# A change to a kernel

A Trainium2 kernel in raw Bass. Each change is traced through the code before it is run; then its result is given, and at the end why.

## The inputs

From the reference program:

~~~python
kernel_name = 'mk_rec_standalone_d1_rec_cafcfc'
_drawn_inputs = setup_inputs
def setup_inputs(seed: int = 0):
    np.random.seed(seed)
    _w = jnp.asarray
    def _rec_inputs():
        import jax
        import jax.numpy as jnp
        _rk = jax.random.key(seed)
        r_cin_inputs = 7.22013e-05 + 1.00017 * jax.random.normal(jax.random.fold_in(_rk, 1), (1024, 32, 64), jnp.float32)
        return r_cin_inputs
    r_cin_inputs = _rec_inputs()
    def _L0_rec_setup():
        import jax, jax.numpy as jnp
        import numpy as np
        FIELD = 32
        DIM = 64
        LAYER_SIZE = (128, 128)
        def _cin(x, weights, biases):
            B, F, D = x.shape
            hidden = x
            finals = []
            n_layers = len(weights)
            for i, (w, b) in enumerate(zip(weights, biases)):
                size = w.shape[0]
                z = jnp.einsum('bhd,bfd->bhfd', hidden, x).reshape(B, hidden.shape[1] * F, D)
                y = jnp.einsum('bcd,oc->bod', z, w) + b[None, :, None]
                y = jax.nn.relu(y)
                if i != n_layers - 1:
                    hidden, direct = (y[:, :size // 2, :], y[:, size // 2:, :])
                else:
                    direct = y
                finals.append(direct)
            return jnp.concatenate(finals, axis=1).sum(-1)
        key = jax.random.key(seed)
        ks = jax.random.split(key, 5)
        B = 4096
        x = jax.random.normal(ks[0], (B, FIELD, DIM), dtype=jnp.float32)
        field_nums = [FIELD]
        params = {}
        for i, size in enumerate(LAYER_SIZE):
            in_ch = field_nums[-1] * field_nums[0]
            fan = 1.0 / np.sqrt(in_ch)
            params[f'w{i}'] = jax.random.uniform(ks[1 + 2 * i % 4], (size, in_ch), minval=-fan, maxval=fan, dtype=jnp.float32)
            params[f'b{i}'] = jax.random.uniform(ks[2 + 2 * i % 4], (size,), minval=-fan, maxval=fan, dtype=jnp.float32)
            field_nums.append(size // 2)
        return {'cin_inputs': x, 'w0': params['w0'], 'b0': params['b0'], 'w1': params['w1'], 'b1': params['b1']}
    _L0_rec_all = _L0_rec_setup()
    _L0_rec_in = {k: v for k, v in _L0_rec_all.items() if k in ('w0', 'b0', 'w1', 'b1', )}
    del _L0_rec_all
    return {
        "r_cin_inputs": r_cin_inputs,
        "L0_rec_w0": _L0_rec_in["w0"],
        "L0_rec_b0": _L0_rec_in["b0"],
        "L0_rec_w1": _L0_rec_in["w1"],
        "L0_rec_b1": _L0_rec_in["b1"],
    }
def setup_inputs(seed=0):
    import zlib
    import numpy as np
    out = dict(_drawn_inputs(seed))
    spreads = {}
    factors = {}
    for name, (base, spread) in spreads.items():
        noise = np.random.default_rng([zlib.crc32(name.encode()), seed]).standard_normal(out[name].shape)
        drawn = base * np.exp(spread * noise) if base else spread * noise
        out[name] = jnp.asarray(drawn.astype(out[name].dtype))
    for name, factor in factors.items():
        out[name] = (out[name] * factor).astype(out[name].dtype)
    return out
~~~

## The kernel

This version passes the check below. Lines that stand in the diff are not repeated here, as marked.

~~~python
from contextlib import ExitStack
import concourse.bass as bass
from concourse import mybir
ALU = mybir.AluOpType
ACT = mybir.ActivationFunctionType
F32 = mybir.dt.float32
F32R = mybir.dt.float32r
AX_X = mybir.AxisListType.X
P = 128
QUAD = 32
BATCH, FIELD, DIM = 1024, 32, 64
SIZE = 128
HID = SIZE // 2
COLS = BATCH * DIM
BANK = 512
C = 2 * BANK
NCHUNK = COLS // C
BPC = C // DIM
CQ = C // 4
T1 = 4
# ... lines 21 to 54 stand in the diff
    eng.wait_ge(sem, value)
def build(nc, x2, w1a, w1b, wsq, w2, sel, bias, out_direct, out_top):
    with ExitStack() as ctx:
        def sb(name, shape, dt=F32):
            return ctx.enter_context(nc.sbuf_tensor(name, shape, dt))
        def ps(name, shape):
            return ctx.enter_context(nc.psum_tensor(name, shape, F32))
        def sem(name):
            return ctx.enter_context(nc.semaphore(name))
# ... lines 64 to 72 stand in the diff
        top = sb("top", [P, C])
        sum_direct = sb("sum_direct", [P, BATCH // 2])
        sum_top = sb("sum_top", [P, BATCH])
# ... lines 76 to 82 stand in the diff
        raw_w2 = x_rot[:, 1, 0:2, :].rearrange("p a (t o) -> p (a t) o", o=SIZE)
        raw_w1a = x_rot[:, 1, 2, 0:T1 * SIZE].rearrange("p (t o) -> p t o", o=SIZE)
        raw_w1b = x_rot[:, 1, 3, 0:T1 * SIZE].rearrange("p (t o) -> p t o", o=SIZE)
        raw_wsq = x_rot[:, 1, 4, 0:4 * SIZE].rearrange("p (g o) -> p g o", o=SIZE)
        raw_sel = x_rot[:, 1, 5, :].rearrange("p (t o) -> p t o", o=P)
        folded_w1 = x_rot[:, 1, 6, 0:T1 * SIZE].rearrange("p (t o) -> p t o", o=SIZE)
# ... lines 89 to 109 stand in the diff
        s_hidden = sem("s_hidden")
        s_direct = sem("s_direct")
        s_top = sem("s_top")
        s_red1 = sem("s_red1")
# ... lines 114 to 191 stand in the diff
            sp.dma_start(out_top, sum_top[:, :]).then_inc(s_out, 16)
# ... lines 193 to 239 stand in the diff
                    for g in range(4):
# ... lines 241 to 285 stand in the diff
                wait(act, s_red1, n)
                for half in range(2):
# ... lines 288 to 441 stand in the diff
    from concourse.bass_utils import run_bass_kernel_spmd
    x = np.asarray(r_cin_inputs)
    rows = np.ascontiguousarray(x.transpose(1, 0, 2)).reshape(FIELD, COLS)
    x2 = np.concatenate([rows, rows], axis=0)
    p = np.arange(P)
    q, i = p // QUAD, p % QUAD
    w0 = np.asarray(L0_rec_w0).reshape(SIZE, FIELD, FIELD)
    t1 = np.arange(1, T1 + 1)
    row_field = np.broadcast_to((i + 4 * q) % FIELD, (T1, P))
    rot_field = (i[None] + t1[:, None] + 8 * q[None]) % FIELD
    w1a = w0[:, row_field, rot_field].transpose(2, 1, 0)
    w1b = w0[:, rot_field, row_field].transpose(2, 1, 0).copy()
    w1b[3 * QUAD:, T1 - 1, :] = 0
    wsq = np.zeros((P, 4, SIZE), np.float32)
    wsq[p, q] = w0[:, i, i].T
    w1 = np.asarray(L0_rec_w1).reshape(SIZE, HID, FIELD)
    t2 = np.array(TILE2)
    w2 = w1[:, np.broadcast_to(p % HID, (T2, P)), (i[None] + t2[:, None] + 8 * q[None]) % FIELD]
    w2 = w2.transpose(2, 1, 0)
    sel = np.zeros((P, NCAST, P), np.float32)
    for m, t in enumerate(CAST):
        f = (i + t + 8 * q) % FIELD
        sel[f, m, p] = 1
        sel[QUAD + (f - 4) % FIELD, m, p] = 1
    bias = np.stack([np.asarray(L0_rec_b0), np.asarray(L0_rec_b1)], axis=1)
    arrays = {"x2": x2, "w1a": w1a, "w1b": w1b, "wsq": wsq, "w2": w2, "sel": sel, "bias": bias}
    arrays = {k: np.ascontiguousarray(v) for k, v in arrays.items()}
    nc = bacc.Bacc("TRN2", target_bir_lowering=False, num_devices=1)
    args = [nc.dram_tensor(k, v.shape, mybir.dt.from_np(v.dtype), kind="ExternalInput").ap()
            for k, v in arrays.items()]
    out_direct = nc.dram_tensor("out_direct", (P, BATCH // 2), F32, kind="ExternalOutput").ap()
    out_top = nc.dram_tensor("out_top", (P, BATCH), F32, kind="ExternalOutput").ap()
    build(nc, *args, out_direct, out_top)
    got = run_bass_kernel_spmd(nc, [arrays], core_ids=[0]).results[0]
    direct = np.asarray(got["out_direct"]).reshape(2, HID, NCHUNK, BPC // 2).transpose(2, 0, 3, 1)
    direct = direct.reshape(BATCH, HID)
    return np.ascontiguousarray(np.concatenate([direct, np.asarray(got["out_top"]).T], axis=1))
~~~

## The check

Each version is built for the chip and then run in the instruction-level simulator with its race detector on. The run must end, and the outputs must be finite and agree with the reference within bounds. A version can fail by a data race, a semaphore race, a deadlock, NaN or inf, wrong values, a read of memory that it has not written, or a refusal by the build. The simulator fills memory that was never written with NaN and refuses most reads of bytes that still belong to an earlier tile. The race detector takes semaphore waits and drains, with what follows from them, as order. Queue order serves between TensorE's matmuls and transposes, except in the row-tile case below; on another engine it does not order a compute instruction's write after an earlier compute instruction's read, whatever the distance. It also counts as data races, when nothing orders them, two engines on one PSUM bank and 32-partition quadrant, reads included; two matmuls from different row tiles of one tiling mode into one bank and quadrant; and two Pool instructions in which different Q7 cores both read or both write the same 16 partitions, the cores being counted from each operand's start partition. A wait on an engine's compute instruction covers its earlier compute instructions. Most reads of SBUF or PSUM bytes last written under another tensor's name are refused, padding included.

## Change 1, to the kernel above

~~~diff
--- before.py
+++ after.py
@@ -21,34 +21,62 @@
 T2 = HID * FIELD // P
 LOADED = 8
 NCAST = T2 - LOADED
-RING2, RING1 = 4, 2
+RING = 5
 CAST = [t for t in range(T2) if not 1 <= t <= LOADED]
 TILE2 = [m // 2 + 1 if m % 2 == 0 else CAST[m // 2] for m in range(T2)]
-POOL, DVE, NATIVE = "pool", "dve", "native"
-KIND1 = [POOL, POOL, POOL, POOL]
-KIND2 = [POOL, DVE, POOL, NATIVE, POOL, DVE, POOL, NATIVE,
-         POOL, DVE, POOL, NATIVE, POOL, DVE, POOL, NATIVE]
 L1_BEFORE = {0: 0, 2: 1, 4: 2, 6: 3}
 STEPS = []
 for _pos in range(T2):
     if _pos in L1_BEFORE:
         STEPS.append((1, L1_BEFORE[_pos]))
     STEPS.append((2, _pos))
-RELU2_AFTER, XS_AFTER, SQ_AFTER, RELU1_AFTER = 1, 2, 3, 13
-RED1_AFTER, RED2_AFTER = 2, 4
+STEPS1 = [s for s in STEPS if s[0] == 1]
+STEPS2 = [s for s in STEPS if s[0] == 2]
+KINDS = dict(zip(STEPS, "PVPPVPPVPPVPNPVPPVPN"))
+POOL, DVE, NATIVE, SPLIT, ANY = "P", "V", "N", "PV", "PVN"
+RELU2_AFTER, XS_AFTER, SQ_AFTER, RELU1_AFTER = 1, 2, 4, 14
+RED1_AFTER, RED2_AFTER = 2, 5
 SQ_BEFORE_L1 = 3
 SUB_LAG = 2
-CAST_AHEAD = 4
-def kind(step):
-    return (KIND1 if step[0] == 1 else KIND2)[step[1]]
-def split_before(step):
-    kinds = KIND1 if step[0] == 1 else KIND2
-    return sum(k != NATIVE for k in kinds[:step[1]])
-def subs_before(step, who):
-    kinds = KIND1 if step[0] == 1 else KIND2
-    return sum(k == who for k in kinds[:step[1]])
-NSPLIT1 = sum(k != NATIVE for k in KIND1)
-NSPLIT2 = sum(k != NATIVE for k in KIND2)
+LOW_LAG = 1
+CAST_AHEAD = 5
+class Round:
+    def __init__(self, r, parity, prev=None, layer1=True, layer2=True):
+        self.r, self.parity, self.prev = r, parity, prev
+        self.layer1, self.layer2 = layer1, layer2
+        self.steps = STEPS if layer1 and layer2 else STEPS1 if layer1 else STEPS2
+    def count(self, n, kinds=ANY):
+        here = sum(KINDS[s] in kinds for s in self.steps[:n])
+        if not self.layer2:
+            return here
+        return (sum(KINDS[s] in kinds for s in STEPS1)
+                + sum(KINDS[s] in kinds for s in STEPS) * self.r + here)
+    def slot(self, n):
+        return (n if not self.layer2 else len(STEPS1) + n) % RING
+    def back(self, n, k):
+        if n >= k:
+            return self, n - k
+        if self.prev is None:
+            return None
+        return self.prev.back(len(self.prev.steps) + n, k)
+assert len(STEPS) % RING == 0
+def rounds(eng, one_round, between=None):
+    first = Round(-1, 1, layer2=False)
+    one_round(first)
+    if between:
+        between()
+    second = Round(0, 0, first)
+    one_round(second)
+    one_round(Round(1, 1, second))
+    with eng.Fori(1, NCHUNK // 2 - 1) as pair:
+        even = Round(2 * pair, 0, Round(2 * pair - 1, 1))
+        one_round(even)
+        one_round(Round(2 * pair + 1, 1, even))
+    before = Round(NCHUNK - 2, 0, Round(NCHUNK - 3, 1))
+    one_round(before)
+    last = Round(NCHUNK - 1, 1, before, layer1=False)
+    one_round(last)
+    return last
 def wait(eng, sem, value):
     if isinstance(value, int) and value <= 0:
         return
@@ -64,9 +92,9 @@
         x_row = sb("x_row", [P, C])
         x_rot = sb("x_rot", [P, 2, LOADED, C])
         x_pack = sb("x_pack", [P, CQ])
+        xh_pack, xl_pack = sb("xh_pack", [P, CQ], F32R), sb("xl_pack", [P, CQ], F32R)
         x_parts = sb("x_parts", [P, 2, C], F32R)
-        z1, z1h, z1l = sb("z1", [P, RING1, C]), sb("z1h", [P, RING1, C], F32R), sb("z1l", [P, RING1, C], F32R)
-        z2, z2h, z2l = sb("z2", [P, RING2, C]), sb("z2h", [P, RING2, C], F32R), sb("z2l", [P, RING2, C], F32R)
+        z, zh, zl = sb("z", [P, RING, C]), sb("zh", [P, RING, C], F32R), sb("zl", [P, RING, C], F32R)
         sq, sqh, sql = sb("sq", [P, CQ]), sb("sqh", [P, CQ], F32R), sb("sql", [P, CQ], F32R)
         hidden = sb("hidden", [P, 2, C])
         direct = sb("direct", [P, C // 2])
@@ -76,7 +104,8 @@
         w1h, w1l = sb("w1h", [P, T1, SIZE], F32R), sb("w1l", [P, T1, SIZE], F32R)
         w2h, w2l = sb("w2h", [P, T2, SIZE], F32R), sb("w2l", [P, T2, SIZE], F32R)
         wqh, wql = sb("wqh", [P, 4, SIZE], F32R), sb("wql", [P, 4, SIZE], F32R)
-        natives = [p for p in range(T2) if KIND2[p] == NATIVE]
+        natives = [k for layer, k in STEPS2 if KINDS[layer, k] == NATIVE]
+        assert all(KINDS[s] != NATIVE for s in STEPS1)
         w2n = sb("w2n", [P, max(1, len(natives)), SIZE])
         select = sb("select", [P, NCAST, P], F32R)
         biases = sb("biases", [P, 2])
@@ -89,21 +118,26 @@
         y1 = ps("y1", [P, C])
         y2 = ps("y2", [P, C])
         cast = ps("cast", [P, 2, C])
-        s_weights = sem("s_weights")
+        s_weights1 = sem("s_weights1")
+        s_weights2 = sem("s_weights2")
         s_folded = sem("s_folded")
-        s_whigh = sem("s_whigh")
-        s_wready = sem("s_wready")
+        s_w1high = sem("s_w1high")
+        s_w1low = sem("s_w1low")
+        s_w2high = sem("s_w2high")
+        s_w2low = sem("s_w2low")
         s_row = sem("s_row")
         s_pack = sem("s_pack")
         s_rot = [[sem(f"s_rot{par}_{t}") for t in range(LOADED)] for par in range(2)]
+        s_zero = sem("s_zero")
         s_xh = sem("s_xh")
         s_xl = sem("s_xl")
+        s_parts = sem("s_parts")
         s_cast = sem("s_cast")
-        s_prod = {1: sem("s_prod1"), 2: sem("s_prod2")}
-        s_high = {1: sem("s_high1"), 2: sem("s_high2")}
-        s_low = {(1, POOL): sem("s_low1p"), (2, POOL): sem("s_low2p"),
-                 (1, DVE): sem("s_low1v"), (2, DVE): sem("s_low2v")}
-        s_mm = {1: sem("s_mm1"), 2: sem("s_mm2")}
+        s_prod = sem("s_prod")
+        s_high = sem("s_high")
+        s_low = {POOL: sem("s_low_pool"), DVE: sem("s_low_dve")}
+        s_mmhigh = sem("s_mmhigh")
+        s_mmlow = sem("s_mmlow")
         s_sq = sem("s_sq")
         s_sql = sem("s_sql")
         s_sqmm = sem("s_sqmm")
@@ -114,78 +148,79 @@
         s_red2 = sem("s_red2")
         s_out = sem("s_out")
         s_carry = sem("s_carry")
-        z = {1: z1, 2: z2}
-        zh = {1: z1h, 2: z2h}
-        zl = {1: z1l, 2: z2l}
-        ring = {1: RING1, 2: RING2}
-        tiles = {1: T1, 2: T2}
-        nsplit = {1: NSPLIT1, 2: NSPLIT2}
-        NWHIGH = 5
-        NWLOW = 3
-        def chunk_of(c, layer):
-            return c + 1 if layer == 1 else c
-        def steps_of(l1, l2):
-            return [s for s in STEPS if (l1 if s[0] == 1 else l2)]
-        def each_round(eng, one_round):
-            one_round(-1, 0, True, False)
-            one_round(0, 0, True, True)
-            one_round(1, 1, True, True)
-            with eng.Fori(1, NCHUNK // 2 - 1) as pair:
-                one_round(2 * pair, 0, True, True)
-                one_round(2 * pair + 1, 1, True, True)
-            one_round(NCHUNK - 2, 0, True, True)
-            one_round(NCHUNK - 1, 1, False, True)
-        def rot_source(t, col):
-            rows = x2[t:t + 1, bass.ds(col, C)]
-            return bass.AP(rows.tensor, rows.offset, [[8 * COLS, 4], [COLS, QUAD], [1, C]])
-        def row_source(col):
-            rows = x2[0:1, bass.ds(col, C)]
-            return bass.AP(rows.tensor, rows.offset, [[4 * COLS, 4], [COLS, QUAD], [1, C]])
-        def pack_source(col):
-            rows = x2[0:1, bass.ds(col, C)]
-            return bass.AP(rows.tensor, rows.offset, [[CQ, 4], [COLS, QUAD], [1, CQ]])
+        W1_HIGH, W2_HIGH = 2, 2 + len(natives)
+        def rows_of_x(col, quadrant_step, first, width):
+            at = x2[first:first + 1, bass.ds(col, C)]
+            return bass.AP(at.tensor, at.offset, [[quadrant_step, 4], [COLS, QUAD], [1, width]])
+        def subtract(eng, R, n):
+            who = KINDS[R.steps[n]]
+            eng.wait_ge(s_high, R.count(n + 1, SPLIT))
+            used = R.back(n, RING)
+            if used:
+                wait(eng, s_mmlow, used[0].count(used[1] + 1, SPLIT))
+            eng.tensor_tensor(zl[:, R.slot(n), :], z[:, R.slot(n), :], zh[:, R.slot(n), :].bitcast(F32),
+                              ALU.subtract).then_inc(s_low[who], 1)
         block = ctx.enter_context(nc.Block())
         @block.sync
         def _(sp):
-            def load_row(c):
-                sp.dma_start(x_row[:, :], row_source(c * C)).then_inc(s_row, 16)
-                sp.dma_start(x_pack[:, :], pack_source(c * C)).then_inc(s_pack, 16)
-            def load_rot(c, par, t):
-                sp.dma_start(x_rot[:, par, t - 1, :], rot_source(t, c * C)).then_inc(s_rot[par][t - 1], 16)
+            def load_row(n):
+                sp.dma_start(x_row[:, :], rows_of_x(n * C, 4 * COLS, 0, C)).then_inc(s_row, 16)
+            def load_pack(n):
+                sp.dma_start(x_pack[:, :], rows_of_x(n * C, CQ, 0, CQ)).then_inc(s_pack, 16)
+            def load_rot(n, par, t):
+                sp.dma_start(x_rot[:, par, t - 1, :], rows_of_x(n * C, 8 * COLS, t, C))\
+                  .then_inc(s_rot[par][t - 1], 16)
+            def unpack(n, par):
+                carry(s_xl, n + 1)
+                if not isinstance(n, int) or n >= 2:
+                    carry(s_cast, NCAST * (n - 1))
+                for quad, pack in enumerate((xh_pack, xl_pack)):
+                    for g in range(4):
+                        part = x_parts[quad * QUAD:(quad + 1) * QUAD, par, g * CQ:(g + 1) * CQ]
+                        sp.dma_start(part.bitcast(F32), pack[g * QUAD:(g + 1) * QUAD, :].bitcast(F32))\
+                          .then_inc(s_parts, 16)
+            def carry(sem, value):
+                sp.wait_ge(sem, value)
+                sp.sem_inc(s_carry, 1)
             load_row(0)
-            for t in range(1, T1 + 1):
+            load_rot(0, 0, 1)
+            sp.dma_start(raw_w1a, w1a).then_inc(s_weights1, 16)
+            sp.dma_start(raw_w1b, w1b).then_inc(s_weights1, 16)
+            load_pack(0)
+            sp.dma_start(raw_wsq, wsq).then_inc(s_weights1, 16)
+            sp.dma_start(biases[:, :], bias).then_inc(s_weights1, 16)
+            for t in range(2, T1 + 1):
                 load_rot(0, 0, t)
-            sp.dma_start(biases[:, :], bias).then_inc(s_weights, 16)
-            sp.dma_start(raw_w1a, w1a).then_inc(s_weights, 16)
-            sp.dma_start(raw_w1b, w1b).then_inc(s_weights, 16)
-            sp.dma_start(raw_wsq, wsq).then_inc(s_weights, 16)
-            sp.dma_start(raw_sel, sel).then_inc(s_weights, 16)
-            sp.dma_start(raw_w2, w2).then_inc(s_weights, 16)
+            sp.dma_start(raw_sel, sel).then_inc(s_weights2, 16)
+            sp.dma_start(raw_w2, w2).then_inc(s_weights2, 16)
+            sp.wait_ge(s_zero, 1)
+            unpack(0, 0)
             for t in range(T1 + 1, LOADED + 1):
                 load_rot(0, 0, t)
-            sp.wait_ge(s_wready, NWLOW)
-            sp.wait_ge(s_whigh, NWHIGH)
-            for t in range(1, LOADED + 1):
-                load_rot(1, 1, t)
-            def before_dma(sem, value):
-                sp.wait_ge(sem, value)
-                sp.sem_inc(s_carry, 1)
-            def one_round(c, par, l1, l2):
-                for layer, k in steps_of(l1, l2):
-                    if layer == 2 and k % 2 == 0:
-                        before_dma(s_prod[2], T2 * c + k + 1)
-                        load_rot(c + 2, par, TILE2[k])
-                    if layer == 1 and k == T1 - 1:
-                        before_dma(s_prod[1], T1 * (c + 2))
-                        before_dma(s_xl, c + 2)
-                        before_dma(s_sq, 2 * (c + 2))
-                        load_row(c + 2)
-            one_round(-1, 1, True, False)
-            one_round(0, 0, True, True)
-            one_round(1, 1, True, True)
-            with sp.Fori(1, NCHUNK // 2 - 1) as pair:
-                one_round(2 * pair, 0, True, True)
-                one_round(2 * pair + 1, 1, True, True)
+            def one_round(R):
+                for n, (layer, k) in enumerate(R.steps):
+                    if layer == 2 and k % 2 == 0 and R.layer1 and not is_late(R):
+                        carry(s_prod, R.count(n + 1))
+                        load_rot(R.r + 2, R.parity, TILE2[k])
+                    if n == SQ_AFTER + 1 and R.layer1 and R.layer2:
+                        unpack(R.r + 1, 1 - R.parity)
+                        if not is_late(R):
+                            carry(s_sq, 2 * (R.r + 2))
+                            load_pack(R.r + 2)
+                    if layer == 1 and k == T1 - 1 and not is_late(R):
+                        carry(s_prod, R.count(n + 1))
+                        load_row(R.r + 2)
+            def is_late(R):
+                return isinstance(R.r, int) and R.r + 2 >= NCHUNK
+            def second_chunk():
+                sp.wait_ge(s_w1low, 2)
+                sp.wait_ge(s_w2high, W2_HIGH)
+                sp.wait_ge(s_w2low, 1)
+                for t in range(1, LOADED + 1):
+                    load_rot(1, 1, t)
+                carry(s_sq, 2)
+                load_pack(1)
+            rounds(sp, one_round, second_chunk)
             sp.wait_ge(s_red1, NCHUNK)
             sp.dma_start(out_direct, sum_direct[:, :]).then_inc(s_out, 16)
             sp.wait_ge(s_red2, NCHUNK)
@@ -193,47 +228,50 @@
             sp.wait_ge(s_out, 32)
         @block.tensor
         def _(pe):
-            pe.wait_ge(s_whigh, NWHIGH)
-            pe.wait_ge(s_wready, NWLOW)
-            def spread(c, par, m):
+            def spread(R, k):
+                chunk, m = R.r, k // 2
                 if m == 0:
-                    wait(pe, s_xl, c + 1)
-                wait(pe, s_prod[2], T2 * c + 2 * m - 2)
+                    pe.wait_ge(s_parts, 8 * 16 * (chunk + 1))
+                Q, pos = (R, k - 4) if k >= 4 else (R.prev, T2 + k - 4)
+                if Q.layer2:
+                    pe.wait_ge(s_prod, Q.count(Q.steps.index((2, pos)) + 1))
                 for h in range(2):
                     mm = pe.matmul(cast[:, m % 2, h * BANK:(h + 1) * BANK], select[:, m, :],
-                                   x_parts[:, par, h * BANK:(h + 1) * BANK], start=True, stop=True)
+                                   x_parts[:, R.parity, h * BANK:(h + 1) * BANK], start=True, stop=True)
                 mm.then_inc(s_cast, 1)
-            def products(c, layer, k):
-                step, y = (layer, k), (y1 if layer == 1 else y2)
-                n = chunk_of(c, layer)
-                slot = k % ring[layer]
-                first, last = k == 0, k == tiles[layer] - 1
-                if first and layer == 1:
-                    wait(pe, s_hidden, 2 * n)
-                    wait(pe, s_direct, 2 * n)
-                if first and layer == 2:
-                    wait(pe, s_top, n)
-                if kind(step) == NATIVE:
-                    pe.wait_ge(s_prod[layer], tiles[layer] * n + k + 1)
+            def high_part(R, n):
+                step = layer, k = R.steps[n]
+                if k == 0 and layer == 1:
+                    wait(pe, s_hidden, 2 * (R.r + 1))
+                    wait(pe, s_direct, 2 * (R.r + 1))
+                if k == 0 and layer == 2:
+                    wait(pe, s_top, R.r)
+                if KINDS[step] == NATIVE:
+                    pe.wait_ge(s_prod, R.count(n + 1))
+                    y, last = (y2, k == T2 - 1)
                     for h in range(2):
                         mm = pe.matmul(y[:, h * BANK:(h + 1) * BANK], w2n[:, natives.index(k), :],
-                                       z[layer][:, slot, h * BANK:(h + 1) * BANK],
-                                       start=first, stop=last, skip_group_check=True)
-                    mm.then_inc(s_mm[layer], 1)
-                    return
-                wh, wl = (w1h, w1l) if layer == 1 else (w2h, w2l)
-                pe.wait_ge(s_high[layer], nsplit[layer] * n + split_before(step) + 1)
-                for w, part in ((wl, zh), (wh, zh), (wh, zl)):
-                    if part is zl:
-                        who = kind(step)
-                        kinds = KIND1 if layer == 1 else KIND2
-                        pe.wait_ge(s_low[layer, who], kinds.count(who) * n + subs_before(step, who) + 1)
-                    for h in range(2):
-                        mm = pe.matmul(y[:, h * BANK:(h + 1) * BANK], w[:, k, :],
-                                       part[layer][:, slot, h * BANK:(h + 1) * BANK],
-                                       start=first and w is wl, stop=last and part is zl,
-                                       skip_group_check=True)
-                mm.then_inc(s_mm[layer], 1)
+                                       z[:, R.slot(n), h * BANK:(h + 1) * BANK],
+                                       start=False, stop=last, skip_group_check=True)
+                else:
+                    y, wh, wl = (y1, w1h, w1l) if layer == 1 else (y2, w2h, w2l)
+                    pe.wait_ge(s_high, R.count(n + 1, SPLIT))
+                    for w in (wl, wh):
+                        for h in range(2):
+                            mm = pe.matmul(y[:, h * BANK:(h + 1) * BANK], w[:, k, :],
+                                           zh[:, R.slot(n), h * BANK:(h + 1) * BANK],
+                                           start=k == 0 and w is wl, stop=False, skip_group_check=True)
+                mm.then_inc(s_mmhigh, 1)
+            def low_part(R, n):
+                step = layer, k = R.steps[n]
+                y, wh = (y1, w1h) if layer == 1 else (y2, w2h)
+                pe.wait_ge(s_low[KINDS[step]], R.count(n + 1, KINDS[step]))
+                for h in range(2):
+                    mm = pe.matmul(y[:, h * BANK:(h + 1) * BANK], wh[:, k, :],
+                                   zl[:, R.slot(n), h * BANK:(h + 1) * BANK],
+                                   start=False, stop=k == (T1 if layer == 1 else T2) - 1,
+                                   skip_group_check=True)
+                mm.then_inc(s_mmlow, 1)
             def squares(n):
                 pe.wait_ge(s_sql, n + 1)
                 for w, part in ((wql, sqh), (wqh, sqh), (wqh, sql)):
@@ -241,45 +279,54 @@
                         mm = pe.matmul(y1[:, g * CQ:(g + 1) * CQ], w[:, g, :], part[:, :],
                                        start=False, stop=False, skip_group_check=True)
                 mm.then_inc(s_sqmm, 1)
-            def one_round(c, par, l1, l2):
-                for layer, k in steps_of(l1, l2):
-                    if layer == 2:
-                        m, odd = divmod(k + CAST_AHEAD, 2)
-                        if odd and m < NCAST:
-                            spread(c, par, m)
-                        elif odd and l1:
-                            spread(c + 1, 1 - par, m - NCAST)
-                    if layer == 1 and k == SQ_BEFORE_L1:
-                        squares(c + 1)
-                    products(c, layer, k)
-            one_round(-1, 1, True, False)
-            for m in range(CAST_AHEAD // 2):
-                spread(0, 0, m)
-            one_round(0, 0, True, True)
-            one_round(1, 1, True, True)
-            with pe.Fori(1, NCHUNK // 2 - 1) as pair:
-                one_round(2 * pair, 0, True, True)
-                one_round(2 * pair + 1, 1, True, True)
-            one_round(NCHUNK - 2, 0, True, True)
-            one_round(NCHUNK - 1, 1, False, True)
+            def selections(R, n):
+                at = n + CAST_AHEAD
+                if at >= len(R.steps):
+                    if not R.layer1:
+                        return
+                    nxt = next_round(R)
+                    at -= len(R.steps)
+                    if at < len(nxt.steps) and nxt.steps[at][0] == 2 and nxt.steps[at][1] % 2:
+                        spread(nxt, nxt.steps[at][1])
+                elif R.steps[at][0] == 2 and R.steps[at][1] % 2:
+                    spread(R, R.steps[at][1])
+            def next_round(R):
+                last = isinstance(R.r, int) and R.r == NCHUNK - 2
+                return Round(R.r + 1, 1 - R.parity, R, layer1=not last)
+            def one_round(R):
+                for n, step in enumerate(R.steps):
+                    if R.layer2:
+                        selections(R, n)
+                    if step == (1, SQ_BEFORE_L1):
+                        squares(R.r + 1)
+                    behind = R.back(n, LOW_LAG)
+                    behind = behind and KINDS[behind[0].steps[behind[1]]] != NATIVE and behind
+                    if behind and KINDS[step] == NATIVE:
+                        low_part(*behind)
+                    high_part(R, n)
+                    if behind and KINDS[step] != NATIVE:
+                        low_part(*behind)
+            def first_selections():
+                pe.wait_ge(s_w2high, W2_HIGH)
+                pe.wait_ge(s_w2low, 1)
+                first = Round(0, 0, Round(-1, 1, layer2=False))
+                for layer, k in first.steps[:CAST_AHEAD]:
+                    if layer == 2 and k % 2:
+                        spread(first, k)
+            pe.wait_ge(s_w1high, W1_HIGH)
+            pe.wait_ge(s_w1low, 2)
+            rounds(pe, one_round, first_selections)
         @block.scalar
         def _(act):
-            act.wait_ge(s_weights, 96)
-            act.activation(w2h[:, :, :], raw_w2, ACT.Copy).then_inc(s_whigh, 1)
-            act.activation(wqh[:, :, :], raw_wsq, ACT.Copy).then_inc(s_whigh, 1)
-            act.activation(select[:, :, :], raw_sel, ACT.Copy).then_inc(s_whigh, 1)
-            for n, p in enumerate(natives):
-                last = act.activation(w2n[:, n, :], raw_w2[:, p, :], ACT.Copy)
-            last.then_inc(s_whigh, 1)
-            act.wait_ge(s_folded, 2)
-            act.activation(w1h[:, :, :], folded_w1, ACT.Copy).then_inc(s_whigh, 1)
-            def relu_top(n):
-                act.wait_ge(s_mm[2], T2 * (n + 1))
-                wait(act, s_red2, n)
+            def relu_top(R):
+                act.wait_ge(s_mmhigh, R.count(len(R.steps)))
+                wait(act, s_red2, R.r)
                 act.activation(top[:, :], y2[:, :], ACT.Relu, bias=biases[:, 1:2]).then_inc(s_top, 1)
-            def relu_layer1(n, par):
-                act.wait_ge(s_mm[1], T1 * (n + 1))
-                wait(act, s_prod[2], T2 * (n - 1))
+            def relu_layer1(R):
+                n, par = R.r + 1, 1 - R.parity
+                act.wait_ge(s_mmlow, R.count(R.steps.index((1, T1 - 1)) + 1, SPLIT))
+                if R.prev is not None and R.layer2:
+                    act.wait_ge(s_prod, R.prev.count(len(R.prev.steps)))
                 for half in range(2):
                     act.activation(hidden[half * HID:(half + 1) * HID, par, :], y1[0:HID, :],
                                    ACT.Relu, bias=biases[0:HID, 0:1]).then_inc(s_hidden, 1)
@@ -288,154 +335,137 @@
                     act.activation(direct[half * HID:(half + 1) * HID, :],
                                    y1[HID:P, half * BANK:(half + 1) * BANK],
                                    ACT.Relu, bias=biases[HID:P, 0:1]).then_inc(s_direct, 1)
-            def split_x(n, par):
-                act.wait_ge(s_row, 16 * (n + 1))
-                wait(act, s_cast, NCAST * (n - 1))
-                act.activation(x_parts[:, par, :], x_row[:, :], ACT.Copy).then_inc(s_xh, 1)
+            def split_x(n):
+                act.wait_ge(s_pack, 16 * (n + 1))
+                wait(act, s_parts, 8 * 16 * n)
+                act.activation(xh_pack[:, :], x_pack[:, :], ACT.Copy).then_inc(s_xh, 1)
             def square(n):
                 act.wait_ge(s_pack, 16 * (n + 1))
                 wait(act, s_sqmm, n)
                 act.activation(sq[:, :], x_pack[:, :], ACT.Square).then_inc(s_sq, 1)
                 act.activation(sqh[:, :], x_pack[:, :], ACT.Square).then_inc(s_sq, 1)
-            def one_round(c, par, l1, l2):
-                for layer, k in steps_of(l1, l2):
-                    at = STEPS.index((layer, k))
-                    if kind((layer, k)) != NATIVE:
-                        n, slot = chunk_of(c, layer), k % ring[layer]
-                        act.wait_ge(s_prod[layer], tiles[layer] * n + k + 1)
-                        act.activation(zh[layer][:, slot, :], z[layer][:, slot, :], ACT.Copy)\
-                           .then_inc(s_high[layer], 1)
-                    if at == RELU2_AFTER and l2 and not (isinstance(c, int) and c == 0):
-                        relu_top(c - 1)
-                    if l2 and l1 and at == XS_AFTER:
-                        split_x(c + 1, 1 - par)
-                    if l2 and l1 and at == SQ_AFTER:
-                        square(c + 1)
-                    if l2 and l1 and at == RELU1_AFTER:
-                        relu_layer1(c + 1, 1 - par)
-            split_x(0, 0)
+            def one_round(R):
+                for n, step in enumerate(R.steps):
+                    if KINDS[step] != NATIVE:
+                        act.wait_ge(s_prod, R.count(n + 1))
+                        used = R.back(n, RING)
+                        if used:
+                            act.wait_ge(s_mmhigh, used[0].count(used[1] + 1))
+                        act.activation(zh[:, R.slot(n), :], z[:, R.slot(n), :], ACT.Copy)\
+                           .then_inc(s_high, 1)
+                    if n == RELU2_AFTER and R.layer2 and R.prev.layer2:
+                        relu_top(R.prev)
+                    if n == XS_AFTER and R.layer1 and R.layer2:
+                        split_x(R.r + 1)
+                    if n == SQ_AFTER and R.layer1 and R.layer2:
+                        square(R.r + 1)
+                    if n == RELU1_AFTER and R.layer1:
+                        relu_layer1(R)
+                if not R.layer2:
+                    relu_layer1(R)
+            act.wait_ge(s_weights1, 64)
+            act.activation(wqh[:, :, :], raw_wsq, ACT.Copy).then_inc(s_w1high, 1)
+            act.wait_ge(s_folded, 1)
+            act.activation(w1h[:, :, :], folded_w1, ACT.Copy).then_inc(s_w1high, 1)
+            split_x(0)
             square(0)
-            one_round(-1, 1, True, False)
-            relu_layer1(0, 0)
-            one_round(0, 0, True, True)
-            one_round(1, 1, True, True)
-            with act.Fori(1, NCHUNK // 2 - 1) as pair:
-                one_round(2 * pair, 0, True, True)
-                one_round(2 * pair + 1, 1, True, True)
-            one_round(NCHUNK - 2, 0, True, True)
-            one_round(NCHUNK - 1, 1, False, True)
-            relu_top(NCHUNK - 1)
+            def second_weights():
+                act.wait_ge(s_weights2, 32)
+                act.activation(select[:, :, :], raw_sel, ACT.Copy).then_inc(s_w2high, 1)
+                act.activation(w2h[:, :, :], raw_w2, ACT.Copy).then_inc(s_w2high, 1)
+                for n, k in enumerate(natives):
+                    act.activation(w2n[:, n, :], raw_w2[:, k, :], ACT.Copy).then_inc(s_w2high, 1)
+            second_weights()
+            relu_top(rounds(act, one_round))
         @block.gpsimd
         def _(pool):
-            def low_x(n, par):
-                rows = slice(QUAD, 2 * QUAD)
+            def low_x(n):
                 pool.wait_ge(s_xh, n + 1)
-                pool.tensor_tensor(x_parts[rows, par, :], x_row[rows, :],
-                                   x_parts[rows, par, :].bitcast(F32), ALU.subtract).then_inc(s_xl, 1)
-                pool.wait_ge(s_xl, n + 1)
+                pool.tensor_tensor(xl_pack[:, :], x_pack[:, :], xh_pack[:, :].bitcast(F32),
+                                   ALU.subtract).then_inc(s_xl, 1)
             def low_square(n):
                 pool.wait_ge(s_sq, 2 * (n + 1))
                 pool.tensor_tensor(sql[:, :], sq[:, :], sqh[:, :].bitcast(F32),
                                    ALU.subtract).then_inc(s_sql, 1)
-            def one_round(c, par, l1, l2):
-                for layer, k in steps_of(l1, l2):
-                    at = STEPS.index((layer, k))
-                    if kind((layer, k)) == POOL:
-                        n, slot = chunk_of(c, layer), k % ring[layer]
-                        pool.wait_ge(s_high[layer], nsplit[layer] * n + split_before((layer, k)) + 1)
-                        pool.tensor_tensor(zl[layer][:, slot, :], z[layer][:, slot, :],
-                                           zh[layer][:, slot, :].bitcast(F32), ALU.subtract)\
-                            .then_inc(s_low[layer, POOL], 1)
-                    if l1 and l2 and at == XS_AFTER:
-                        wl, wk = [s for s in STEPS[:at + 1] if kind(s) == POOL][-1]
-                        kinds = KIND1 if wl == 1 else KIND2
-                        pool.wait_ge(s_low[wl, POOL],
-                                     kinds.count(POOL) * chunk_of(c, wl) + subs_before((wl, wk), POOL) + 1)
-                        low_x(c + 1, 1 - par)
-                    if l1 and l2 and at == SQ_AFTER:
-                        low_square(c + 1)
-            low_x(0, 0)
+            def one_round(R):
+                for n, step in enumerate(R.steps):
+                    if KINDS[step] == POOL:
+                        subtract(pool, R, n)
+                    if n == XS_AFTER and R.layer1 and R.layer2:
+                        low_x(R.r + 1)
+                    if n == SQ_AFTER and R.layer1 and R.layer2:
+                        low_square(R.r + 1)
+            pool.memset(x_parts[:, :, :].bitcast(F32), 0.0).then_inc(s_zero, 1)
+            low_x(0)
             low_square(0)
-            each_round(pool, one_round)
+            rounds(pool, one_round)
         @block.vector
         def _(dve):
-            dve.wait_ge(s_weights, 96)
-            dve.tensor_tensor(folded_w1[:, 0:3, :], raw_w1a[:, 0:3, :], raw_w1b[:, 0:3, :],
-                              ALU.add).then_inc(s_folded, 1)
-            dve.tensor_tensor(folded_w1[:, 3, :], raw_w1a[:, 3, :], raw_w1b[:, 3, :],
-                              ALU.add).then_inc(s_folded, 1)
-            dve.wait_ge(s_whigh, NWHIGH)
-            dve.tensor_tensor(w2l[:, :, :], raw_w2, w2h[:, :, :].bitcast(F32),
-                              ALU.subtract).then_inc(s_wready, 1)
-            dve.tensor_tensor(wql[:, :, :], raw_wsq, wqh[:, :, :].bitcast(F32),
-                              ALU.subtract).then_inc(s_wready, 1)
-            dve.wait_ge(s_folded, 2)
-            dve.tensor_tensor(w1l[:, :, :], folded_w1, w1h[:, :, :].bitcast(F32),
-                              ALU.subtract).then_inc(s_wready, 1)
-            def product(c, par, layer, k):
-                n, slot = chunk_of(c, layer), k % ring[layer]
-                wait(dve, s_mm[layer], tiles[layer] * n + k + 1 - ring[layer])
+            def loads(R, ahead):
+                if isinstance(R.r, int):
+                    return 16 * ((R.r + ahead) // 2 + 1)
+                return 8 * (R.r - R.parity) + 16 * ((R.parity + ahead) // 2 + 1)
+            def product(R, n):
+                layer, k = R.steps[n]
+                used = R.back(n, RING)
+                if used:
+                    Q, m = used
+                    who = KINDS[Q.steps[m]]
+                    if who == NATIVE:
+                        dve.wait_ge(s_mmhigh, Q.count(m + 1))
+                    else:
+                        dve.wait_ge(s_low[who], Q.count(m + 1, who))
                 if layer == 1:
-                    lp = 1 - par
+                    par = 1 - R.parity
                     if k == 0:
-                        wait(dve, s_row, 16 * (n + 1))
-                    dve.wait_ge(s_rot[lp][k], loads(n, lp))
-                    dve.tensor_tensor(z1[:, slot, :], x_row[:, :], x_rot[:, lp, k, :],
-                                      ALU.mult).then_inc(s_prod[1], 1)
-                    return
-                if k == 0:
-                    dve.wait_ge(s_hidden, 2 * (n + 1))
-                if k % 2:
-                    dve.wait_ge(s_cast, NCAST * n + k // 2 + 1)
-                    x = cast[:, (k // 2) % 2, :]
+                        dve.wait_ge(s_row, 16 * (R.r + 2))
+                    dve.wait_ge(s_rot[par][k], loads(R, 1))
+                    row, x = x_row[:, :], x_rot[:, par, k, :]
                 else:
-                    dve.wait_ge(s_rot[par][TILE2[k] - 1], loads(n, par))
-                    x = x_rot[:, par, TILE2[k] - 1, :]
-                dve.tensor_tensor(z2[:, slot, :], hidden[:, par, :], x, ALU.mult).then_inc(s_prod[2], 1)
-            def loads(n, par):
-                if isinstance(n, int):
-                    return 16 * (n // 2 + 1)
-                return 8 * (n - par) + 16
-            def low(c, layer, k):
-                n, slot = chunk_of(c, layer), k % ring[layer]
-                dve.wait_ge(s_high[layer], nsplit[layer] * n + split_before((layer, k)) + 1)
-                dve.tensor_tensor(zl[layer][:, slot, :], z[layer][:, slot, :],
-                                  zh[layer][:, slot, :].bitcast(F32), ALU.subtract)\
-                   .then_inc(s_low[layer, DVE], 1)
-            def reduce_direct(n):
-                dve.wait_ge(s_direct, 2 * (n + 1))
-                dve.tensor_reduce(sum_direct[:, bass.ds(n * (BPC // 2), BPC // 2)],
+                    if k == 0:
+                        dve.wait_ge(s_hidden, 2 * (R.r + 1))
+                    if k % 2:
+                        dve.wait_ge(s_cast, NCAST * R.r + k // 2 + 1)
+                        x = cast[:, (k // 2) % 2, :]
+                    else:
+                        if TILE2[k] > T1:
+                            dve.wait_ge(s_rot[R.parity][TILE2[k] - 1], loads(R, 0))
+                        x = x_rot[:, R.parity, TILE2[k] - 1, :]
+                    row = hidden[:, R.parity, :]
+                dve.tensor_tensor(z[:, R.slot(n), :], row, x, ALU.mult).then_inc(s_prod, 1)
+            def reduce_direct(R):
+                dve.wait_ge(s_direct, 2 * (R.r + 1))
+                dve.tensor_reduce(sum_direct[:, bass.ds(R.r * (BPC // 2), BPC // 2)],
                                   direct[:, :].rearrange("p (b d) -> p b d", d=DIM), AX_X, ALU.add)\
                    .then_inc(s_red1, 1)
-            def reduce_top(n):
-                dve.wait_ge(s_top, n + 1)
-                dve.tensor_reduce(sum_top[:, bass.ds(n * BPC, BPC)],
+            def reduce_top(R):
+                dve.wait_ge(s_top, R.r + 1)
+                dve.tensor_reduce(sum_top[:, bass.ds(R.r * BPC, BPC)],
                                   top[:, :].rearrange("p (b d) -> p b d", d=DIM), AX_X, ALU.add)\
                    .then_inc(s_red2, 1)
-            def one_round(c, par, l1, l2):
-                due = []
-                for layer, k in steps_of(l1, l2):
-                    at = STEPS.index((layer, k))
-                    product(c, par, layer, k)
-                    if kind((layer, k)) == DVE:
-                        due.append((at + SUB_LAG, layer, k))
-                    while due and due[0][0] <= at:
-                        low(c, *due.pop(0)[1:])
-                    if l2 and at == RED1_AFTER:
-                        reduce_direct(c)
-                    if l2 and at == RED2_AFTER and not (isinstance(c, int) and c == 0):
-                        reduce_top(c - 1)
-                for _, layer, k in due:
-                    low(c, layer, k)
-            one_round(-1, 1, True, False)
-            one_round(0, 0, True, True)
-            one_round(1, 1, True, True)
-            with dve.Fori(1, NCHUNK // 2 - 1) as pair:
-                one_round(2 * pair, 0, True, True)
-                one_round(2 * pair + 1, 1, True, True)
-            one_round(NCHUNK - 2, 0, True, True)
-            one_round(NCHUNK - 1, 1, False, True)
-            reduce_top(NCHUNK - 1)
+            def one_round(R):
+                for n in range(len(R.steps)):
+                    product(R, n)
+                    behind = R.back(n, SUB_LAG)
+                    if behind and KINDS[behind[0].steps[behind[1]]] == DVE:
+                        subtract(dve, *behind)
+                    if R.layer2 and n == RED1_AFTER:
+                        reduce_direct(R)
+                    if R.layer2 and R.prev.layer2 and n == RED2_AFTER:
+                        reduce_top(R.prev)
+            dve.wait_ge(s_weights1, 64)
+            dve.tensor_tensor(folded_w1, raw_w1a, raw_w1b, ALU.add).then_inc(s_folded, 1)
+            dve.wait_ge(s_w1high, W1_HIGH)
+            dve.wait_ge(s_folded, 1)
+            dve.tensor_tensor(w1l[:, :, :], folded_w1, w1h[:, :, :].bitcast(F32),
+                              ALU.subtract).then_inc(s_w1low, 1)
+            dve.tensor_tensor(wql[:, :, :], raw_wsq, wqh[:, :, :].bitcast(F32),
+                              ALU.subtract).then_inc(s_w1low, 1)
+            dve.wait_ge(s_w2high, W2_HIGH)
+            dve.tensor_tensor(w2l[:, :, :], raw_w2, w2h[:, :, :].bitcast(F32),
+                              ALU.subtract).then_inc(s_w2low, 1)
+            last = rounds(dve, one_round)
+            reduce_top(last)
 def kernel(r_cin_inputs, L0_rec_w0, L0_rec_b0, L0_rec_w1, L0_rec_b1):
     import numpy as np
     import concourse.bacc as bacc
~~~

### Trace

1. The hunks, in order.
 - Constants: one RING = 5 replaces two rings; KINDS becomes a 20-letter string over STEPS; LOW_LAG = 1, CAST_AHEAD = 5; a Round class with count, slot and back; `rounds` drives all engines.
 - Buffers: z, zh, zl of 5 slots; new xh_pack and xl_pack; x_parts is now filled by DMA.
 - Semaphores: s_weights1/2, s_w1high/low, s_w2high/low, s_zero, s_parts, s_prod, s_high, s_low by engine, s_mmhigh, s_mmlow.
 - sync: load_row, load_pack, load_rot, unpack, second_chunk.
 - tensor: high_part and low_part split, the low part one step behind; selections.
 - scalar, gpsimd, vector: rewritten onto Round counts.

2. Step table. L1_BEFORE puts (1,0) before (2,0). STEPS is 0 (1,0) P, 1 (2,0) V, 2 (2,1) P, 3 (1,1) P, 4 (2,2) V, 5 (2,3) P, 6 (1,2) P, 7 (2,4) V, 8 (2,5) P, 9 (1,3) P, 10 (2,6) V, 11 P, 12 (2,8) N, 13 P, 14 V, 15 P, 16 P, 17 V, 18 P, 19 (2,15) N. natives = [8, 15], so W2_HIGH = 4. ACT increments s_w2high once for select, once for w2h and twice for w2n, which is 4. All layer 1 steps are P, so the assert holds.

3. Counts and slots. Round -1 has four steps, in slots 0 to 3. Round 0 step 0 has slot (4+0)%5 = 4, step 1 slot 0, and 20 is a multiple of 5, so later rounds continue the ring. Does the last round break this? Its 16 steps begin at count 4+20r, slot 4, which follows the previous round's step 19, slot 23%5 = 3. For round 0 step 1, back(1,5) gives (round -1, 0), also slot 0. These agree.

4. Ring reuse. Can product n overwrite z while it is read? It waits s_low of step n-5, whose subtraction waited s_high, so both readers are finished; for a native step it waits s_mmhigh. zh waits s_mmhigh of n-5 from PE, and its subtract reader is covered through s_prod. zl waits s_mmlow. All three readers are closed.

5. The x path. Pool clears x_parts and raises s_zero; sync waits `sp.wait_ge(s_zero, 1)` before unpack(0). split_x(n) waits s_parts 128n before rewriting xh_pack, and xl_pack follows through s_xh. PE waits 128(n+1), the full sum of eight DMAs, which is the only value the Trainium skill's DMA page lets mean landed data. load_pack(1) follows the carries of s_xl 1 and s_sq 2, which cover low_x, square and split_x. No unordered access appears here.

6. Loads. For r = 2·pair, ahead 1: 16·pair + 16, chunk 2·pair+1, correct. For r = 2·pair+1, ahead 1: 16·pair + 32, correct. Round -1, ahead 1: 16, correct.

7. Accumulation into y2. Step 1, (2,0), is split, so `start=k == 0 and w is wl` opens both banks. Step 19 is native, and `if behind and KINDS[step] == NATIVE` puts low_part of step 18 ahead of it, so s_mmhigh at the round's end covers all of y2 for relu_top. That question closes.

8. Does the same lag treat y1 properly? In a full round (1,3) is step 9, and its low part is issued after high_part of step 10, a layer 2 step with no y1 wait. relu_layer1 after ACT's step 14 waits s_mmlow through step 9, which is met. In the steady state the cycle is open.

9. Now round -1, whose last step is itself (1,3), n = 3. PE's one_round runs:
 - n=0: back(0,1) has prev None, so only high_part(0).
 - n=1: high 1, low 0. n=2: high 2, low 1. n=3: squares(0), high 3, low 2.
 At the end s_mmhigh = 4 and s_mmlow = 3. low_part(3) has not been issued, and no flush follows the loop.

10. What lies between round -1 and round 0 on PE? `between()` is first_selections: it waits s_w2high 4 and s_w2low 1, then spreads (2,1) with s_parts 128. It contains no low_part. Are its waits met? ACT runs second_weights before its rounds, DVE increments s_w2low before its rounds, and unpack(0) precedes sync's rounds. PE therefore reaches round 0.

11. Round 0, n = 0 on PE, step (1,0), kind P. selections looks at index 5, (2,3), so spread(R,3), m = 1, Q = (round -1, 15); Q.layer2 is false and no wait is added. Next, behind = (round -1, 3), kind P. The step is not native, so `high_part(R, n)` comes before `low_part(*behind)`. high_part has k == 0 and layer 1: `wait(pe, s_hidden, 2 * (R.r + 1))` with R.r = 0 is a wait for s_hidden ≥ 2. The value is positive, so the early return in `wait` does not apply.

12. Who raises s_hidden? Only relu_layer1 on ACT, twice per call. Its first call is after round -1's loop, under `if not R.layer2`. It begins `act.wait_ge(s_mmlow, R.count(R.steps.index((1, T1 - 1)) + 1, SPLIT))`. In round -1 the index is 3, and count(4, "PV") returns here = 4. So ACT needs s_mmlow ≥ 4, while step 9 left it at 3.

13. Could the fourth s_mmlow increment come from elsewhere? s_mmlow is incremented only in low_part, which only PE calls. The next call is low_part(round -1, 3), behind the s_hidden wait in PE's own program. PE's early LDWEIGHTS movement does not carry a later instruction past a wait on its sequencer. PE waits for ACT, and ACT waits for PE: a closed cycle.

14. The other engines: DVE in round 0 computes step 0, then step 1, (2,0), waits s_hidden 2 and stops. Sync and Pool stop behind their counts. Nothing breaks the cycle on any schedule.

15. Could another failure be met earlier? The z buffers shrink from 18 slots of 4 KiB to 15, and the packs add 2 KiB, so space falls. Pool's operands are all SBUF. DMAs use equal dtypes through bitcast. The PSUM writers before the halt are y1 and cast, in separate banks, with no other engine on either yet.

16. Weighing: the PE–ACT cycle is certain and arrives at the first round boundary. The start-up races examined are closed by s_zero, s_parts and the weight semaphores. The forecast is a run that stops with PE at s_hidden ≥ 2 and ACT at s_mmlow ≥ 4.

Verdict before the run: it deadlocks (chance of passing: 3 in 100).

### Result

The version deadlocked.

~~~text
DeadlockException: Deadlock detected!
simulate(): machine quiescent with 12 timeline(s) still parked — deadlock:
  Core 0: ACT waits for PE, PE waits for ACT.
  The program has branches, so an instruction said to be still to come may never run.
  Core 0: ACT is stuck at I-1811 (Activation, kernel.py:331): s_mmlow (Sem135) is 3 and must be >= 4. PE I-476 (Matmult, kernel.py:270) would add 1, but comes 6 instructions after I-469, where PE is stuck; 104 more instructions would add to it.
  Core 0: PE is stuck at I-469 (EventSemaphore, just before kernel.py:261): s_hidden (Sem139) is 0 and must be >= 2. ACT I-1811 (Activation, kernel.py:331) would add 1, but ACT is stuck at it; 11 more instructions would add to it.
  Core 0: PL is stuck at I-2356 (TensorTensor, kernel.py:161): s_high (Sem131) is 4 and must be >= 5. ACT I-1816 (Activation, kernel.py:354) would add
~~~

## Trying a fix

Steps 9 to 13 found it: I-469 is PE's s_hidden ≥ 2 wait, I-1811 ACT's s_mmlow ≥ 4, value 3, I-476 the deferred low part. It must precede that wait. Separately, `xl_pack` is unrotated, so `sel` must address row `QUAD + f`.

~~~diff
--- before.py
+++ after.py
@@ -302,8 +302,9 @@
                     behind = R.back(n, LOW_LAG)
                     behind = behind and KINDS[behind[0].steps[behind[1]]] != NATIVE and behind
-                    if behind and KINDS[step] == NATIVE:
+                    low_first = n == 0 or KINDS[step] == NATIVE
+                    if behind and low_first:
                         low_part(*behind)
                     high_part(R, n)
-                    if behind and KINDS[step] != NATIVE:
+                    if behind and not low_first:
                         low_part(*behind)
             def first_selections():
@@ -493,5 +494,5 @@
         f = (i + t + 8 * q) % FIELD
         sel[f, m, p] = 1
-        sel[QUAD + (f - 4) % FIELD, m, p] = 1
+        sel[QUAD + f, m, p] = 1
     bias = np.stack([np.asarray(L0_rec_b0), np.asarray(L0_rec_b1)], axis=1)
     arrays = {"x2": x2, "w1a": w1a, "w1b": w1b, "wsq": wsq, "w2": w2, "sel": sel, "bias": bias}
~~~

At round 0, step 0, the low part of (1,3) now precedes the s_hidden wait, so s_mmlow reaches 4 and relu_layer1 can run before y1 reopens. Later rounds end on a native step, so their counts stay unchanged. The selection edit pairs each high part with its own field's low part; the old offset would have given slightly wrong sums. The main risk is a later race or start-up cycle that the halt hid; the recounted waits show none. Chance of passing: 85 in 100.

The patched version passed the check.

The run confirms that the deadlock is gone; the patched version was not run on a chip. The patch cures it. As in the version that deadlocked, the low part of (1,3) of round -1 stands behind `first_selections`, whose waits on s_w2high, s_w2low and s_parts do not need `relu_layer1`. A low part issued at the end of round -1 would also break the cycle. The `sel` hunk follows from the printed layouts.

## Why change 1 failed

An increment must not stand, in its engine's program, behind a wait that needs it through another engine. The semaphore waits of PE and ACT give this rule. Before the change, `products` issued a step's `zl` matmuls before it returned, so no low part crossed a round boundary.

A chip would hang too: the Trainium skill's page on hangs names an unsatisfiable set of semaphore waits as a cause.

The trace in hindsight. The forecast was right. Steps 9 to 13 decided it, and they hold.

Step 5 follows the order of the x path but not which field each row holds. The old `row_source` steps 4 fields per quadrant, which the 4 in `sel[QUAD + (f - 4) % FIELD, m, p] = 1` matched. `load_pack` steps columns instead, so row QUAD + j of x_parts now holds the low part of field j.

The first run settles only the deadlock. The patched version ran to its end, past the first round boundary, with the race detector on.

To carry over. When a change delays work in a software pipeline, check at every round boundary, those of short first and last rounds included, that the delayed item is issued before any wait that depends, through another engine, on that item's own increment.
